# A change to a kernel

A Trainium2 kernel in Tile. Each change is traced through the code before it is run; then its result is given, and at the end why.

## The inputs

From the reference program:

~~~python
kernel_name = 'mk_decoder_postln_d4_seqx_r8_b645d0'
~~~

The reference program's inputs, by name, type and shape:

~~~text
x: float32 [4, 512, 128]
ctx_1024: float32 [4, 154, 128]
mask_BxSxS2_ik1: int32 [4, 512, 154]
mask_Bx1xSxS2_bk1: bool [4, 1, 512, 154]
L0_attn_Wq: float32 [128, 128]
L0_attn_bq: float32 [128]
L0_attn_Wk: float32 [128, 128]
L0_attn_bk: float32 [128]
L0_attn_Wv: float32 [128, 128]
L0_attn_bv: float32 [128]
L0_attn_Wo: float32 [128, 128]
L0_attn_bo: float32 [128]
L0_xattn_Wq: float32 [128, 128]
L0_xattn_bq: float32 [128]
L0_xattn_Wk: float32 [128, 128]
L0_xattn_bk: float32 [128]
L0_xattn_Wv: float32 [128, 128]
L0_xattn_bv: float32 [128]
L0_xattn_gamma: float32 [128]
L0_xattn_beta: float32 [128]
L0_ffn_w1_w: float32 [512, 128]
L0_ffn_w1_s: float32 [512]
L0_ffn_w2_w: float32 [512, 128]
L0_ffn_w2_s: float32 [512]
L0_ffn_h1_w: float32 [512, 512]
L0_ffn_h1_s: float32 [512]
L0_ffn_h2_w: float32 [512, 512]
L0_ffn_h2_s: float32 [512]
L0_ffn_w3_w: float32 [128, 512]
L0_ffn_w3_s: float32 [128]
L1_attn_W_in: float32 [128, 512]
L1_attn_conv_w: float32 [256, 4]
L1_attn_conv_b: float32 [256]
L1_attn_W_x: float32 [256, 40]
L1_attn_W_dt: float32 [8, 256]
L1_attn_b_dt: float32 [256]
L1_attn_A_log: float32 [256, 16]
L1_attn_D: float32 [256]
L1_attn_W_out: float32 [256, 128]
L1_xattn_Wq: float32 [128, 128]
L1_xattn_bq: float32 [128]
L1_xattn_Wk: float32 [128, 128]
L1_xattn_bk: float32 [128]
L1_xattn_Wv: float32 [128, 128]
L1_xattn_bv: float32 [128]
L1_xattn_Wo: float32 [128, 128]
L1_xattn_bo: float32 [128]
L1_ffn_w_q: float32 [128, 512]
L1_ffn_w_k: float32 [128, 512]
L1_ffn_w_gate: float32 [128, 64]
L1_ffn_value_experts: float32 [8, 8, 128, 64]
L1_ffn_output_experts: float32 [8, 8, 64, 128]
L2_attn_w_q: float32 [128, 1024]
L2_attn_w_kv: float32 [128, 1024]
L2_attn_w_o: float32 [1024, 128]
L2_attn_k_weights: float32 [1, 16, 1, 64]
L2_xattn_Wq: float32 [128, 128]
L2_xattn_bq: float32 [128]
L2_xattn_Wk: float32 [128, 128]
L2_xattn_bk: float32 [128]
L2_xattn_Wv: float32 [128, 128]
L2_xattn_bv: float32 [128]
L2_xattn_Wo: float32 [128, 128]
L2_xattn_bo: float32 [128]
L2_ffn_dw_kernel: float32 [128, 1, 3]
L2_ffn_dw_bias: float32 [128]
L2_ffn_pw_w: float32 [128, 128]
L2_ffn_pw_b: float32 [128]
L2_ffn_router_w: float32 [8, 128]
L2_ffn_router_b: float32 [8]
L2_ffn_expert_w: float32 [8, 128, 128]
L2_ffn_expert_b: float32 [8, 128]
L2_ffn_out_w: float32 [128, 128]
L2_ffn_out_b: float32 [128]
L2_ffn_norm_w: float32 [128]
L2_ffn_ff_down_w: float32 [32, 128]
L2_ffn_ff_down_b: float32 [32]
L2_ffn_ff_up_w: float32 [128, 32]
L2_ffn_ff_up_b: float32 [128]
L3_attn_W_down: float32 [128, 128]
L3_attn_tokeys: float32 [16, 8, 8]
L3_attn_toqueries: float32 [16, 8, 8]
L3_attn_tovalues: float32 [16, 8, 8]
L3_attn_W_unify: float32 [128, 128]
L3_attn_b_unify: float32 [128]
L3_xattn_Wq: float32 [128, 128]
L3_xattn_Wk: float32 [128, 128]
L3_xattn_Wv: float32 [128, 128]
L3_xattn_Wo: float32 [128, 128]
L3_ffn_shared_gate: float32 [128, 352]
L3_ffn_shared_up: float32 [128, 352]
L3_ffn_shared_down: float32 [352, 128]
L3_ffn_routed_gate: float32 [7, 128, 352]
L3_ffn_routed_up: float32 [7, 128, 352]
L3_ffn_routed_down: float32 [7, 352, 128]
L3_ffn_Wr: float32 [128, 7]
L3_ffn_routing_bias: float32 [7]
~~~

## The kernel

This version passes the check below. Parts that the changes do not touch are left out, as marked.

~~~python
# ... lines 1 to 5 stand in the diff
from concourse import mybir
from concourse._compat import with_exitstack
from concourse.masks import make_causal_mask, make_identity
F32 = mybir.dt.float32
BF16 = mybir.dt.bfloat16
U8 = mybir.dt.uint8
I32 = mybir.dt.int32
AF = mybir.ActivationFunctionType
ALU = mybir.AluOpType
AX = mybir.AxisListType
PE, ACT = mybir.EngineType.PE, mybir.EngineType.Activation
DVE, POOL = mybir.EngineType.DVE, mybir.EngineType.Pool
P = 128
B, S, D = 4, 512, 128
NT = S // P
H, DK = 16, 8
KC = 154
KR = KC - P
# ... lines 24 to 31 left out
def _rows(v):
    v = np.asarray(v).reshape(1, -1)
    return np.broadcast_to(v, (P, v.shape[1]))
def _cols(v):
    return np.asarray(v).reshape(-1, P).T
def _fold(w):
    w = np.asarray(w)
    return w.reshape(-1, P, w.shape[1]).transpose(1, 0, 2).reshape(P, -1)
def _tall(w):
    w = np.asarray(w)
    out = np.zeros((P, w.shape[1]), w.dtype)
    out[: w.shape[0]] = w
    return out
# ... lines 45 to 60 stand in the diff
    for h in range(H):
        out[h, :, h, :] = t[h].T
    return out.reshape(P, P)
def _rope_tables():
    freq = np.exp(np.arange(0, D, 2, dtype=np.float32) * np.float32(-np.log(10000.0) / D))
    ang = np.arange(S, dtype=np.float32)[:, None] * freq[None, :]
    return _fold(np.cos(ang).astype(np.float32)), _fold(np.sin(ang).astype(np.float32))
def _layer_params(name, p):
    if name == "L0_attn":
# ... lines 70 to 84 stand in the diff
            out |= dict(bo=_rows(p["bo"]))
        if "gamma" in p:
            out |= dict(gamma=_rows(p["gamma"]), beta=_rows(p["beta"]))
        return out
    if name == "L0_ffn":
        return dict(
            w1=p["w1_w"].T, w2=p["w2_w"].T, s1=_cols(p["w1_s"]), s2=_cols(p["w2_s"]),
            h1=_fold(p["h1_w"].T), h1s=_cols(p["h1_s"]), h2=_fold(p["h2_w"].T), h2s=_cols(p["h2_s"]),
            w3=_fold(p["w3_w"].T), s3=_rows(p["w3_s"]),
# ... lines 94 to 96 left out
        for at in (0, 64, 96):
# ... lines 98 to 108 left out
        return dict(wq=p["w_q"], wk=p["w_k"], wg=p["w_gate"], ve=ve, oe=oe)
    if name in ("L1_ffn", "L2_attn"):
        return dict(wq=p["w_q"], wkv=p["w_kv"], kw=_cols(p["k_weights"]), wo=_fold(p["w_o"]))
    if name == "L2_ffn":
        return dict(
            dwk=p["dw_kernel"].reshape(P, 3), dwb=_cols(p["dw_bias"]), pw=p["pw_w"].T, pwb=_cols(p["pw_b"]),
            rw=p["router_w"].T, rb=_rows(p["router_b"]),
            ew=p["expert_w"].transpose(2, 0, 1).reshape(P, -1), eb=_rows(p["expert_b"]),
            ow=p["out_w"].T, ob=_rows(p["out_b"]), nw=_rows(p["norm_w"]),
            dn=p["ff_down_w"].T, dnb=_tall(p["ff_down_b"].reshape(-1, 1)), up=_tall(p["ff_up_w"].T),
            upb=_rows(p["ff_up_b"]),
        )
# ... lines 121 to 127 stand in the diff
        gate = np.concatenate([p["shared_gate"][None], p["routed_gate"]]).transpose(1, 0, 2).reshape(P, -1)
        up = np.concatenate([p["shared_up"][None], p["routed_up"]]).transpose(1, 0, 2).reshape(P, -1)
        dn = np.concatenate([p["shared_down"][None], p["routed_down"]])
        full = np.zeros((8, 3 * P, P), dn.dtype)
        full[:, : dn.shape[1]] = dn
        dn = full.reshape(8, 3, P, P).transpose(2, 0, 1, 3).reshape(P, -1)
        return dict(wr=p["Wr"], rb=_rows(p["routing_bias"]), gate=gate, up=up, dn=dn)
# ... lines 135 to 142 left out
def decoder_kernel(ctx: ExitStack, tc: tile.TileContext, x, ctxT, mask1, mask3, packs, offsets, out, layers):
    nc = tc.nc
    PSUM = bass.MemoryType.PSUM
    const = ctx.enter_context(tc.tile_pool(name="const", bufs=1))
# ... lines 147 to 152 stand in the diff
            return
        if "close" in bank:
            bank.pop("close").close()
        stack = bank["close"] = ExitStack()
        bank["top"] = top
        for name in top:
            bank[name] = stack.enter_context(tc.tile_pool(name=f"ps_{name}", bufs=1, space=PSUM))
    for name, bufs in (("s", 2), ("y", 1), ("v", 1)):
        bank[name] = ctx.enter_context(tc.tile_pool(name=f"ps_{name}", bufs=bufs, space=PSUM))
    ctx.callback(lambda: bank["close"].close())
    def next_of(kind):
        names = ring[kind]
        n = turns[names] = turns.get(names, -1) + 1
        return names[n % len(names)]
    def psum2(name):
        at = next_of("s")
        return bank[at].tile([P, 2, 512], F32, tag=at, name=name)
    def psum_pair(name):
        at = next_of("p")
        if at == "yv":
# ... lines 173 to 180 stand in the diff
        return bank[at].tile([P, 512], dtype, tag=at, name=name)
    def psum_v(name, at="v"):
        return bank[at].tile([P, 512], F32, tag=at, name=name)
    xres = xpool.tile([P, B * NT, D], F32, tag="x", name="x_in")
    def load_x(b):
        nc.sync.dma_start(xres[:, b * NT : (b + 1) * NT, :], x[b].rearrange("(t p) d -> p t d", p=P))
    weights = {}
    def load_weights(i):
        name = layers[i]
# ... lines 190 to 202 stand in the diff
    mk3 = const.tile([P, B * NT, KC], U8, name="mk3")
    mk1 = const.tile([P, B * NT, KC], U8, name="mk1")
    nc.sync.dma_start(ctx_sb, ctxT.rearrange("b d k -> d b k"))
    nc.sync.dma_start(mk3, mask3.rearrange("b o (t p) k -> p (b o t) k", p=P))
    def load_mask1(side):
        with tc.tile_pool(name="mask_raw", bufs=1, side=side) as mp:
            raw = mp.tile([P, B * NT, KC], I32, name="raw")
            nc.sync.dma_start(raw, mask1.rearrange("b (t p) k -> p (b t) k", p=P))
            yield
            nc.vector.tensor_scalar(mk1, raw, 0.0, None, ALU.is_equal)
    ctx.enter_context(tc.manual_schedule(engines={PE, ACT, DVE, POOL}))
    ident = const.tile([P, P], F32, name="ident")
# ... lines 215 to 222 stand in the diff
    for e in range(8):
# ... lines 224 to 235 stand in the diff
    diagl = const.tile([P, 4], F32, name="diagl")
    nc.vector.tensor_reduce(diagl, ident.rearrange("p (g k) -> p g k", g=4)[:, :, :KR], AX.X, ALU.max)
    turn = [0]
    def evacuate(dst, src):
        turn[0] ^= 1
        if turn[0]:
            nc.scalar.copy(dst, src)
        else:
            nc.vector.tensor_copy(dst, src)
    def ln_stats(ys, n, tag):
        mv = small.tile([P, n, 2], F32, tag=f"mv{tag}", name=f"mv{tag}")
        for t in range(n):
            st = small.tile([P, 6], F32, tag="st", name="st")
# ... lines 249 to 266 left out
    def with_bias(b, rows, pool, cur, bufs=1):
        xs = cur["x"][:, b * NT : (b + 1) * NT, :]
        xb = pool.tile([P, NT, D], F32, tag="xb", name="xb", bufs=bufs)
        nc.gpsimd.tensor_tensor(xb, xs, rows[:, None, :].to_broadcast([P, NT, D]), ALU.add)
        return xb
    READY, TAIL, PIECE = "ready", "tail", "piece"
    class Room:
        def __init__(self, name, side):
            self.name, self.side, self.open = name, side, []
        def take(self, kind, bufs=2):
            stack = ExitStack()
            self.open.append(stack)
            return stack.enter_context(tc.tile_pool(name=f"{self.name}_{kind}", bufs=bufs, side=self.side))
# ... lines 280 to 308 stand in the diff
        return avs
    def divided(avs, o, j):
        pt = psum_a("pto")
        for qt in range(NT):
            nc.tensor.transpose(pt[:, qt * P : (qt + 1) * P], avs[:, qt * P : (qt + 1) * P], ident)
        ptv = pt.rearrange("p (t g k) -> p t g k", t=NT, g=4)
        rec = small.tile([P, NT, 4], F32, tag="rec", name="rec")
        nc.vector.reciprocal(rec, ptv[:, :, :, DK])
        nc.vector.tensor_tensor(
            o[:, :, 4 * j : 4 * j + 4, :], ptv[:, :, :, :DK], rec[:, :, :, None].to_broadcast([P, NT, 4, DK]), ALU.mult
        )
    def out_pieces(b, o, w, keep, cur, new, last, split=False):
# ... lines 321 to 340 left out
    def finish_pieces(b, ys, new, last, split=False):
# ... lines 342 to 354 left out
    class Agenda(dict):
# ... lines 356 to 359 left out
        def first(self, step, pieces):
            for i, f in enumerate(pieces):
                self.setdefault(step + i, []).insert(0, f)
        def run(self, step):
            for f in self.pop(step, []):
                f()
        def rest(self):
            while self:
                for f in self.pop(min(self)):
# ... lines 369 to 397 stand in the diff
            def values():
                pv = psum_a("pv")
                for kt in range(NT):
                    nc.tensor.matmul(
                        pv[:, kt * P : (kt + 1) * P], lhsT=src[:, kt * P : (kt + 1) * P], rhs=w["wv"],
                        start=True, stop=True,
                    )
                pvv = pv.rearrange("p (t h d) -> p t h d", t=NT, h=H)
                if "bv" in w:
                    bv = w["bv"].rearrange("p (h d) -> p h d", h=H)[:, None, :, :].to_broadcast([P, NT, H, DK])
                    nc.vector.tensor_tensor(m["v"][:, :, :, :DK], pvv, bv, ALU.add)
# ... lines 409 to 441 stand in the diff
            b, j = divmod(n, 4)
# ... lines 443 to 453 stand in the diff
                for r, st in enumerate(sts):
                    pT = work[0].tile([P, S], F32, tag="pT", name="pT", bufs=12)
                    nc.scalar.activation(pT, st, AF.Exp)
                    weights_of[s, 2 * gp + r] = pT
            return exps
        def sums(s, h):
            n, kt = divmod(s, NT)
            b, j = divmod(n, 4)
            m = made[b]
            if kt == 0 and h == 0:
                m["av"] = psum_v("av")
            part = slice(256 * h, 256 * h + 256)
            for g in range(4):
                nc.tensor.matmul(
                    m["av"][32 * g : 32 * g + 32, part], lhsT=m["v"][:, kt, 4 * j + g, :],
                    rhs=weights_of[s, g][:, part], start=(kt == 0 and h == 0), stop=(kt == NT - 1),
                    skip_group_check=True,
# ... lines 471 to 473 left out
            for g in range(4):
                weights_of.pop((s, g))
            if kt == NT - 1:
                avs = copied(m["av"], keep)
                at = s + LAG + 1
# ... lines 479 to 485 stand in the diff
        def step(s):
            a, v = s + LEAD, s - LAG
            for h in range(2):
                red = first(a, h) if a < steps else None
                exps = second(s, 1 - h) if 0 <= s < steps else None
                if red:
                    red()
                if exps:
# ... lines 494 to 508 stand in the diff
        for s in range(-LEAD, 0):
            step(s)
            yield PIECE
            for f in agenda.pop(s, []):
                f()
                yield PIECE
# ... lines 515 to 521 stand in the diff
            agenda.run(s)
            yield PIECE
        room.leave(2)
        yield TAIL
        yield from agenda.rest()
# ... lines 527 to 547 left out
    def l3_attn(w, cur, new, last, room):
        keep, pool = room.take("keep"), room.take("early")
        def source(b):
            xd = pool.tile([P, S], F32, tag="xd", name="xd", bufs=1)
            def down():
                pd = psum_a("xd")
                nc.tensor.matmul(pd, lhsT=w["wd"], rhs=cur["xT"][:, b, :], start=True, stop=True)
                evacuate(xd, pd)
            return xd, [down]
        yield from self_attention(w, source, DK ** -0.25, DK ** -0.25, room, keep, pool, cur, new, last)
# ... lines 558 to 572 stand in the diff
        def masks(b):
            bt = slice(b * NT, (b + 1) * NT)
            mq = pool.tile([P, NT, KC], BF16, tag="mq", name="mq")
            nc.vector.tensor_scalar(mq, mask[:, bt, :], 0.0, MASKED, ALU.not_equal, ALU.mult)
# ... lines 577 to 580 left out
            def turn_over(dst, of):
# ... lines 582 to 584 left out
                evacuate(dst, pt)
            def leftover():
                nc.gpsimd.memset(ml, 0.0)
                nc.gpsimd.tensor_copy(ml[:, :, :, :KR], mq[:, :, None, P:].to_broadcast([P, NT, 4, KR]))
            return [
                lambda: (turn_over(mT, lambda t: mq[:, t, :P]), leftover()),
                lambda: turn_over(mlT, lambda t: ml[:, t].rearrange("p g k -> p (g k)")),
            ]
        def prepare(b):
# ... lines 594 to 622 stand in the diff
                nc.tensor.matmul(pv[:, :P], lhsT=cb[:, :P], rhs=w["wv"], start=True, stop=True)
                for g in range(4):
                    nc.tensor.matmul(
                        pv[32 * g : 32 * g + KR, P : 2 * P], lhsT=cb[:, P:KC], rhs=w["wv"], start=True, stop=True,
                        skip_group_check=True,
                    )
                pm = pv[:, :P].rearrange("p (h d) -> p h d", d=DK)
                if "bv" in w:
                    nc.vector.tensor_tensor(m["v"][:, 0, :, :DK], pm, w["bv"].rearrange("p (h d) -> p h d", d=DK), ALU.add)
                else:
                    nc.vector.tensor_copy(m["v"][:, 0, :, :DK], pm)
                for g in range(4):
                    rows = slice(32 * g, 32 * g + KR)
                    of = pv[rows, P : 2 * P].rearrange("p (j g d) -> p j g d", g=4, d=DK)[:, :, g, :]
                    to = m["v2"][rows, :, g, :DK]
                    if "bv" in w:
                        bv = w["bv"][rows, :].rearrange("p (j g d) -> p j g d", g=4, d=DK)[:, :, g, :]
                        nc.vector.tensor_tensor(to, of, bv, ALU.add)
                    else:
# ... lines 642 to 649 stand in the diff
            scs, sts = [], []
            if a is not None:
                ma, ja = made[a // 4], a % 4
                for qp in range(2):
                    sc = psum2("scx")[:, :, : 2 * KC].rearrange("p r (i k) -> p r i k", k=KC)
                    scs.append(sc)
                    if mask is not None:
                        for r in range(2):
                            nc.tensor.matmul(
                                sc[:, r], lhsT=identb, rhs=ma["mq"][:, 2 * qp : 2 * qp + 2, :], start=True,
                                stop=False, skip_group_check=True,
                            )
            if n is not None:
                mn, jn = made[n // 4], n % 4
                sts = [psum_a("stx") for r in range(2)]
                if mask is not None:
                    for st in sts:
                        nc.tensor.matmul(st, lhsT=identb, rhs=mn["mT"], start=True, stop=False, skip_group_check=True)
# ... lines 668 to 689 stand in the diff
                pT = work[0].tile([P, S], F32, tag="pTx", name="pTx", bufs=8)
                nc.scalar.activation(pT, st, AF.Exp)
                weights_of[n, 2 * (1 - gp) + r] = pT
        def left(n):
            b, j = divmod(n, 4)
            m = made[b]
# ... lines 696 to 705 stand in the diff
        def sums(n):
            b, j = divmod(n, 4)
            av = made[b]["av"] = psum_v("avx")
            for g in range(4):
                nc.tensor.matmul(
                    av[32 * g : 32 * g + 32, :], lhsT=made[b]["v"][:, 0, 4 * j + g, :], rhs=weights_of.pop((n, g)),
                    start=True, stop=False, skip_group_check=True,
                )
        def more_sums(n):
# ... lines 715 to 735 left out
            if j == 3:
# ... lines 737 to 743 left out
                def outer():
                    applied(ys, zt, NT, *stats)
                    nc.gpsimd.tensor_tensor(ys, ys, w["gamma"][:, None, :].to_broadcast([P, NT, D]), ALU.mult)
                    nc.gpsimd.tensor_tensor(ys, ys, w["beta"][:, None, :].to_broadcast([P, NT, D]), ALU.add)
                    nc.gpsimd.tensor_tensor(ys, ys, xs, ALU.add)
                agenda.add(n + 2, [inner, outer] + finish_pieces(b, ys, new, last, split=True))
        def step(n):
            a = n + 2 if n + 2 < units else None
            now = n if 0 <= n < units else None
            half(a, now, 0)
# ... lines 754 to 760 stand in the diff
                yield PIECE
            half(a, now, 1)
            if 0 <= n - 1 < units:
# ... lines 764 to 769 stand in the diff
        yield PIECE
        for n in range(-2, 0):
            yield from step(n)
        yield READY
        work.append(room.take("work"))
        for n in range(units + 1):
            if n % 4 == 0 and n // 4 + 1 < B:
                (agenda.first if n else agenda.add)(n, prepare(n // 4 + 1))
            yield from step(n)
# ... lines 779 to 785 left out
        return cross_attention(w, cur, new, last, room, 1.0, shuffled=True)
# ... lines 787 to 801 left out
    class Causal:
# ... lines 803 to 805 left out
        def __init__(self, pool, room):
            self.ap, self.room, self.work = pool, room, None
            self.mask = pool.tile([P, P], BF16, name="cmaskb", bufs=1)
            make_causal_mask(nc, self.mask, MASKED)
            self.nm = {}
            self.pr = {}
            self.pT = {}
        def scores(self, u, part, q, k):
            sc = psum2("scc")
            for i, (qt, at) in enumerate(self.PARTS[part]):
                n = (qt + 1) * P
                for r in range(2):
                    rows = slice(64 * r, 64 * r + 64)
                    nc.tensor.matmul(
                        sc[:, r, at : at + n], lhsT=q[rows, qt * P : n], rhs=k[rows, :n], start=(i == 0), stop=False,
                        skip_group_check=True,
                    )
            for qt, at in self.PARTS[part]:
                for r in range(2):
                    nc.tensor.matmul(
                        sc[:, r, at + qt * P : at + (qt + 1) * P], lhsT=identb, rhs=self.mask, start=False, stop=True,
                        skip_group_check=True,
                    )
            nt = len(self.PARTS[part])
            nm = small.tile([P, 2, 2], F32, tag=f"nm{part}", name="nm")
# ... lines 831 to 833 left out
            def maxima():
                for i, (qt, at) in enumerate(self.PARTS[part]):
                    nc.vector.tensor_reduce(nm[:, i, :], sc[:, :, at : at + (qt + 1) * P], AX.X, ALU.max, negate=True)
            def exps():
                for i, (qt, at) in enumerate(self.PARTS[part]):
                    to = at + (qt + 1) * P
# ... lines 840 to 852 left out
        def turned(self, u, part):
            pt = psum2("ptc")
            for p in range(3):
                for kt, at in self.KEYS[part]:
                    for r in range(2):
                        for qt, of in sorted(self.PARTS[p]):
                            if qt >= kt:
                                to, lo = at + (qt - kt) * P, of + kt * P
# ... lines 861 to 867 left out
        def products(self, u, part, av, v, end=False):
            for kt, at in self.KEYS[part]:
                n = S - kt * P
                for r in range(2):
                    nc.tensor.matmul(
                        av[64 * r : 64 * r + 64, kt * P :], lhsT=v[:, kt, 64 * r : 64 * r + 64],
                        rhs=self.pT[u, part][:, r, at : at + n], start=(kt == 0), stop=end,
                        skip_group_check=True,
                    )
    def l1_ffn(w, cur, new, last, room):
        NH, NE, DH, NC = 8, 8, 64, 4
# ... lines 879 to 881 left out
        made, gates, yTs, oTs, gTs, waiting = {}, {}, {}, {}, {}, []
# ... lines 883 to 894 left out
        def gate(b):
            src = state_T[:, b, :]
# ... lines 897 to 913 left out
            def split():
                rest = gm.rearrange("p (t c r) e -> p t c (r e)", t=NT, c=NC)
                left = pool.tile([P, NT, NC, 2 * NE], F32, tag="left", name="left", bufs=1)
                for i in range(3):
                    part = pb[:, :, :, i, :]
# ... lines 919 to 932 left out
        def queries_keys(u):
            b, c = divmod(u, NC)
            src, cols = state_T[:, b, :], slice(c * P, (c + 1) * P)
# ... lines 936 to 944 left out
        def values(u, t):
            b, c = divmod(u, NC)
            src = state_T[:, b, :]
            ps = psum2("psve")
            for r in range(2):
                h = 2 * c + r
                nc.tensor.matmul(
                    ps[:, r, :], lhsT=src[:, t * P : (t + 1) * P], rhs=w["ve"][:, h * 512 : (h + 1) * 512],
                    start=True, stop=True,
                )
            tmp = pool.tile([P, 2, NE, DH], F32, tag="vtmp", name="vtmp")
            nc.vector.tensor_tensor(
                tmp, ps.rearrange("p r (e k) -> p r e k", e=NE),
                gates[b][0][:, t, 2 * c : 2 * c + 2, :, None].to_broadcast([P, 2, NE, DH]), ALU.mult,
            )
            of = nc.gpsimd if u else nc.vector
            of.tensor_tensor(tmp[:, :, :4], tmp[:, :, :4], tmp[:, :, 4:], ALU.add)
            of.tensor_tensor(tmp[:, :, :2], tmp[:, :, :2], tmp[:, :, 2:4], ALU.add)
            of.tensor_tensor(
                made[u][2][:, t, :].rearrange("p (r k) -> p r k", r=2), tmp[:, :, 0], tmp[:, :, 1], ALU.add
            )
        def gated(u, ee):
            b, c = divmod(u, NC)
            rows = slice(64 * (c % 2), 64 * (c % 2) + 64)
# ... lines 969 to 978 left out
        def project_next():
            if waiting and (len(waiting) > 1 or waiting[0] == (units - 1, 3)):
                project(*waiting.pop(0))
# ... lines 982 to 1103 left out
    def l2_attn(w, cur, new, last, room):
# ... lines 1105 to 1111 left out
        made, ypo, oTs = {}, {}, {}
        agenda = Agenda()
        state_x, state_T = cur["x"], cur["xT"]
        def queries_keys(u):
            b, c = divmod(u, NC)
            src, cols = state_T[:, b, :], slice(c * P, (c + 1) * P)
# ... lines 1118 to 1125 left out
        def values(u):
            b, c = divmod(u, NC)
            src, cols = state_T[:, b, :], slice(c * P, (c + 1) * P)
            ps = psum_t("psv")
            for t in range(NT):
                nc.tensor.matmul(
                    ps[:, t * P : (t + 1) * P], lhsT=src[:, t * P : (t + 1) * P], rhs=w["wkv"][:, cols],
                    start=True, stop=True,
                )
            v = pool.tile([P, NT, P], F32, tag="v", name="v", bufs=3)
            made[u].append(v)
            nc.vector.tensor_copy(v, ps.rearrange("p (t d) -> p t d", t=NT))
# ... lines 1138 to 1247 left out
        def hidden(b, of, to, wt, ws, tag, oo, rs=(0, 1), later=None):
# ... lines 1249 to 1290 left out
        mask = load_mask1("right" if room.side == "left" else "left")
# ... lines 1292 to 1333 left out
    def l2_ffn(w, cur, new, last, room):
        NE, HID = 8, 32
        steps = B * NT
        keep, pool = room.take("keep"), room.take("early")
        made, agenda, state_T = {}, Agenda(), cur["xT"]
# ... lines 1339 to 1431 left out
        def ends(b):
# ... lines 1433 to 1445 left out
            def scaled():
                for t in range(NT):
                    nc.vector.scalar_tensor_tensor(
                        hn[:, t, :], hp[:, t, :], ms[:, t : t + 1], w["nw"], ALU.mult, ALU.mult
                    )
                nc.gpsimd.tensor_tensor(xb, xb, hn, ALU.add)
# ... lines 1452 to 1486 left out
    def l3_ffn(w, cur, new, last, room):
        NE, HID, NCH = 8, 352, 3
# ... lines 1489 to 1493 left out
        def routed(b):
            src = xT[:, b, :]
# ... lines 1496 to 1523 left out
        def gated(b, e, c):
            src = xT[:, b, :]
# ... lines 1526 to 1567 left out
        steps = B * NE * NCH
# ... lines 1569 to 1588 left out
    def l1_attn(w, cur, new, last, room):
        NS, R, NQ = 16, 8, 2
        steps = NS // NQ
# ... lines 1592 to 1608 left out
        made = {}
        early, late = Agenda(), Agenda()
        def prepare(b):
            src = state_T[:, b, :]
# ... lines 1613 to 1643 left out
            def exponentials(c):
# ... lines 1645 to 1649 left out
                bias = w["bdt"][:, c : c + 1]
# ... lines 1651 to 1715 left out
        def summed(g, c):
# ... lines 1717 to 1720 left out
            for i in range(NQ):
                n = j * NQ + i
                nc.tensor.matmul(
                    m["acc"][c], lhsT=ident, rhs=m["h", j][c][:, i, :], start=(n == 0), stop=(n == NS - 1),
                    skip_group_check=True,
                )
        def outputs(b):
# ... lines 1728 to 1736 left out
            def projected():
                yp = psum_a("yps")
                yps.append(yp)
                for t in range(NT):
                    for c in range(2):
                        nc.tensor.matmul(
                            yp[:, t * P : (t + 1) * P], lhsT=yt[:, c, t * P : (t + 1) * P], rhs=wout[:, c, :],
                            start=(c == 0), stop=(c == 1),
                        )
# ... lines 1746 to 1773 left out
        for g in range(total + 1):
# ... lines 1775 to 1793 left out
            if j == 0 and b >= 1:
                late.run(g)
                pieces = outputs(b - 1)
# ... lines 1797 to 1815 left out
        dict(s=("s",), t=SINGLE, a=SINGLE), dict(s=("s",), t=SINGLE + ("y",), a=SINGLE + ("y",)),
        dict(t=SINGLE, a=SINGLE),
    ]
    FORWARD = [
        dict(p=("s",), t=SINGLE, a=SINGLE), dict(p=("s", "s", "yv"), t=SINGLE, a=SINGLE), dict(p=("s",), t=SINGLE, a=SINGLE),
# ... lines 1821 to 1833 left out
    class Layer:
        def __init__(self, i, cur):
            name = layers[i]
            self.new, self.rings = {}, RINGS.get(name, ATTENTION)
            side = "left" if i % 2 == 0 else "right"
            self.gen = run[name](weights[name], cur, self.new, i == len(layers) - 1, Room(f"l{i}", side))
        def go(self, phase):
            ring.clear()
            ring.update(self.rings[phase])
            return next(self.gen, TAIL) == PIECE
# ... lines 1844 to 1851 left out
    if "L0_ffn" not in layers:
        for _ in load_mask1("left"):
            pass
    if layers[0] in THIRD:
        banks(("s3",))
    layer = Layer(0, cur)
    while layer.go(0):
        pass
    for i, name in enumerate(layers):
# ... lines 1861 to 1867 stand in the diff
        if not last:
# ... lines 1869 to 1876 stand in the diff
            banks(SINGLE)
        after = None if last else Layer(i + 1, layer.new)
        ended, begun = False, last
        pattern = "" if last else ORDER.get(layers[i + 1], "")
        for who in chain(pattern, cycle("ABB")):
            if ended and begun:
                break
            if who == "A":
                ended = ended or not layer.go(2)
# ... lines 1886 to 1890 left out
        layer = after
def kernel(**inputs):
# ... lines 1893 to 1900 left out
    offsets = {}
# ... lines 1902 to 1904 left out
        at, offsets[name] = 0, {}
# ... lines 1906 to 1921 left out
~~~

## The check

Each version is built for the chip and then run in the instruction-level simulator with its race detector on. The run must end, and the outputs must be finite and agree with the reference within bounds. A version can fail by a data race, a semaphore race, a deadlock, NaN or inf, wrong values, a read of memory that it has not written, or a refusal by the build. The simulator fills memory that was never written with NaN and refuses most reads of bytes that still belong to an earlier tile. Tile gives a tile its slot at its first write; tiles of one tag take their slots in the order in which the code first writes them, while other ready work may be reordered; a deadlock over slots is found when the kernel is built.

## Change 1, to the kernel above

~~~diff
--- before.py
+++ after.py
@@ -1,5 +1,5 @@
 from contextlib import ExitStack
-from itertools import chain, cycle
+from itertools import chain, count, cycle
 import numpy as np
 import concourse.bass as bass
 import concourse.tile as tile
@@ -45,16 +45,9 @@
 def _heads(w):
     w = np.asarray(w)
     n = w.shape[0]
-    return w.reshape(n, 4, 4, DK).transpose(0, 2, 1, 3).reshape(n, P)
-def _slot(j):
-    return DK * ((j + 1) % 4)
-def _head_bias(b, extra=0.0):
-    v = np.asarray(b).reshape(4, 4, DK)
-    out = np.zeros((4, 4, 32), np.float32)
-    for j in range(4):
-        out[j, :, DK * j : DK * j + DK] = v[j]
-        out[j, :, _slot(j)] = extra
-    return out.reshape(4, P).T
+    return w.reshape(n, 8, 2, DK).transpose(0, 2, 3, 1).reshape(n, P)
+def _head_bias(b):
+    return _heads(np.asarray(b).reshape(1, -1)).T
 def _block_diag(t):
     t = np.asarray(t)
     out = np.zeros((H, DK, H, DK), t.dtype)
@@ -70,15 +63,13 @@
         cos, sin = _rope_tables()
         return dict(
             cos=cos, sin=sin,
-            wq=_heads(p["Wq"].T), wk=_heads(p["Wk"].T), bq=_head_bias(p["bq"]), bk=_head_bias(p["bk"], 1.0),
+            wq=_heads(p["Wq"].T), wk=_heads(p["Wk"].T), bq=_head_bias(p["bq"]), bk=_head_bias(p["bk"]),
             wv=p["Wv"].T, bv=_rows(p["bv"]), wo=p["Wo"].T, bo=_rows(p["bo"]),
         )
     if name.endswith("xattn"):
         out = dict(wq=_heads(p["Wq"].T), wk=_heads(p["Wk"].T), wv=p["Wv"].T)
         if "bq" in p:
-            out |= dict(bq=_head_bias(p["bq"]), bk=_head_bias(p["bk"], 1.0), bv=_rows(p["bv"]))
-        else:
-            out |= dict(bk=_head_bias(np.zeros(P, np.float32), 1.0))
+            out |= dict(bq=_head_bias(p["bq"]), bk=_head_bias(p["bk"]), bv=_rows(p["bv"]))
         if "Wo" in p:
             out |= dict(wo=p["Wo"].T)
         if "bo" in p:
@@ -121,7 +112,6 @@
     if name == "L3_attn":
         return dict(
             wd=p["W_down"], wq=_heads(_block_diag(p["toqueries"])), wk=_heads(_block_diag(p["tokeys"])),
-            bk=_head_bias(np.zeros(P, np.float32), 1.0),
             wv=_block_diag(p["tovalues"]), wo=p["W_unify"], bo=_rows(p["b_unify"]),
         )
     if name == "L3_ffn":
@@ -147,6 +137,7 @@
     wpool = ctx.enter_context(tc.tile_pool(name="wpool", bufs=2))
     xpool = ctx.enter_context(tc.tile_pool(name="xpool", bufs=2))
     small = ctx.enter_context(tc.tile_pool(name="small", bufs=6))
+    dram = ctx.enter_context(tc.tile_pool(name="dram", bufs=2, space=bass.MemoryType.DRAM))
     bank, ring, turns = {}, {}, {}
     def banks(top):
         if bank.get("top") == top:
@@ -173,8 +164,8 @@
             return [bank[k].tile([P, 512], F32, tag=k, name=name + k) for k in "yv"]
         t = bank[at].tile([P, 2, 512], F32, tag=at, name=name)
         return [t[:, 0, :], t[:, 1, :]]
-    def psum_t(name, shape=(P, 512), dtype=F32):
-        at = next_of("t")
+    def psum_t(name, shape=(P, 512), dtype=F32, kind="t"):
+        at = next_of(kind)
         return bank[at].tile(list(shape), dtype, tag=at, name=name)
     def psum_a(name, dtype=F32):
         at = next_of("a")
@@ -190,13 +181,15 @@
         n = packs[name].shape[1]
         large = name.endswith("ffn")
         w = wpool.tile([P, WMAX[large]], F32, tag=f"w{large}", name=f"w_{name}", bufs=1 if large else 2)
+        weights[name] = {k: w[:, a : a + m] for k, (a, m) in offsets[name].items()}
+        weights[name]["spare"] = w[:, n:]
         for at in range(0, n, 2048):
             to = min(n, at + 2048)
             nc.sync.dma_start(w[:, at:to], packs[name][:, at:to])
-        weights[name] = {k: w[:, a : a + m] for k, (a, m) in offsets[name].items()}
-        weights[name]["spare"] = w[:, n:]
+            yield
     load_x(0)
-    load_weights(0)
+    for _ in load_weights(0):
+        pass
     for b in range(1, B):
         load_x(b)
     ctx_sb = const.tile([P, B, KC], F32, name="ctx_sb")
@@ -215,8 +208,6 @@
     make_identity(nc, ident)
     mhalf = const.tile([P, 4], F32, name="mhalf")
     nc.vector.memset(mhalf, -0.5)
-    nothing = const.tile([P, 4], F32, name="nothing")
-    nc.vector.memset(nothing, 0.0)
     eps5 = const.tile([P, 4], F32, name="eps5")
     nc.vector.memset(eps5, 1.0e-5)
     order = const.tile([P, 8], F32, name="order")
@@ -224,12 +215,8 @@
         nc.vector.memset(order[:, e : e + 1], float(8 - e))
     identb = const.tile([P, P], BF16, name="identb")
     nc.vector.tensor_copy(identb, ident)
-    diag = const.tile([P, 4], F32, name="diag")
-    nc.vector.tensor_reduce(diag, ident.rearrange("p (g k) -> p g k", g=4), AX.X, ALU.max)
-    some = const.tile([P, 4, 4], F32, name="some")
-    nc.vector.tensor_reduce(some, ident.rearrange("p (g j k) -> p j g k", g=4, j=4), AX.X, ALU.max)
-    member = const.tile([P, 4], F32, name="member")
-    nc.vector.tensor_reduce(member, some, AX.X, ALU.max)
+    halves = const.tile([P, 2], BF16, name="halves")
+    nc.vector.tensor_reduce(halves, ident.rearrange("p (r k) -> p r k", r=2), AX.X, ALU.max)
     shifts = const.tile([P, len(LOG1P_T)], F32, name="shifts")
     for i, (_, shift, _) in enumerate(LOG1P_T):
         nc.vector.memset(shifts[:, i : i + 1], shift)
@@ -280,29 +267,74 @@
         def leave(self, n=None):
             for _ in range(len(self.open) if n is None else n):
                 self.open.pop().close()
-    ALL_ROWS = 32
-    def projected(w, rhs, n, pool, name):
-        pj = psum_a("ps_proj")
-        nc.tensor.matmul(pj[:, :n], lhsT=w, rhs=rhs, start=True, stop=True)
-        raw = pool.tile([P, n], F32, tag=name, name=name, bufs=1)
-        nc.scalar.copy(raw, pj[:, :n])
-        return raw
-    def copy_of(dst, raw, scales, bias, j):
-        bias = nothing if bias is None else bias
-        nc.gpsimd.tensor_scalar(
-            dst[:, j, :], raw, scales[:, j : j + 1], bias[:, j : j + 1], ALU.mult, ALU.add
-        )
     def scaled(what, scale, pool, name):
         if scale == 1.0:
             return what
-        t = pool.tile([P, 4], F32, name=name, bufs=1)
+        t = pool.tile([P, 1], F32, name=name, bufs=1)
         nc.vector.tensor_scalar(t, what, scale, None, ALU.mult)
         return t
-    def link_maxima(nm, qT, j):
-        pm = psum_a("pmx")
-        for qt in range(NT):
-            nc.tensor.transpose(pm[:, qt * P : (qt + 1) * P], nm[:, qt].rearrange("p g k -> p (g k)"), ident)
-        nc.vector.tensor_tensor(qT[:, j, :], qT[:, j, :], pm, ALU.add)
+    Q_PART, K_PART, AT = (0, 0, 1, 1, 0, 2), (0, 1, 0, 1, 2, 0), (0, 8, 16, 24, 48, 56)
+    SLOT = 32
+    class Operands:
+        def __init__(self, pool, keys):
+            self.pool, self.keys = pool, keys
+            self.q = [pool.tile([P, 8, S], BF16, name=f"qP{i}", bufs=1) for i in range(2)]
+            self.k = [pool.tile([P, 8, keys], BF16, name=f"kP{i}", bufs=1) for i in range(2)]
+            self.nm = [pool.tile([P, 4 * NT, 64], BF16, name=f"nmP{i}", bufs=1) for i in range(2)]
+            self.top = {}
+        def clear(self, i):
+            for t in (self.q[i], self.k[i]):
+                for at in (SLOT, 64 + SLOT):
+                    nc.gpsimd.memset(t[at : at + 16, :, :], 0.0)
+            for at in (SLOT, 64 + SLOT):
+                nc.gpsimd.memset(self.k[i][at : at + 3, :, :], 1.0)
+            nc.gpsimd.memset(self.nm[i], 0.0)
+        def again(self, i):
+            for at in (SLOT, 64 + SLOT):
+                nc.gpsimd.memset(self.q[i][at : at + 3, :, :], 0.0)
+        def fill(self, dst, order, w, rhs, n, scale, bias, name):
+            pj = psum_a("ps_proj")
+            nc.tensor.matmul(pj[:, :n], lhsT=w, rhs=rhs, start=True, stop=True)
+            raw = self.pool.tile([P, n], F32, tag=f"raw{name}", name="raw", bufs=1)
+            if bias is None:
+                nc.scalar.activation(raw, pj[:, :n], AF.Copy, scale=scale)
+            else:
+                nc.scalar.activation(raw, pj[:, :n], AF.Identity, bias=bias, scale=scale)
+            part = self.pool.tile([P, 3, n], BF16, tag=f"part{name}", name="part", bufs=1)
+            nc.gpsimd.tensor_copy(part[:, 0, :], raw)
+            nc.gpsimd.tensor_tensor(raw, raw, part[:, 0, :], ALU.subtract)
+            nc.gpsimd.tensor_copy(part[:, 1, :], raw)
+            nc.gpsimd.tensor_tensor(part[:, 2, :], raw, part[:, 1, :], ALU.subtract)
+            far = dram.tile([3, P, n], BF16, tag=f"far{name}{n}", name="far")
+            for i in range(3):
+                nc.sync.dma_start(far[i], part[:, i, :])
+            for i in range(3):
+                for of, at in zip(order, AT):
+                    for r in range(2):
+                        if of == i:
+                            nc.sync.dma_start(
+                                dst[64 * r + at : 64 * r + at + DK, :, :],
+                                far[i, 64 * r : 64 * r + 64, :].rearrange("(k p) c -> k p c", k=DK),
+                            )
+        def maxima(self, n):
+            if n not in self.top:
+                self.top[n] = small.tile([P, NT, 4], F32, tag="top", name="top")
+            return self.top[n]
+        def split_maxima(self, n):
+            top = self.top.pop(n).rearrange("p t g -> p (t g)")
+            to = [self.nm[n % 2][:, :, SLOT + i] for i in range(3)]
+            nc.gpsimd.tensor_copy(to[0], top)
+            nc.gpsimd.tensor_tensor(top, top, to[0], ALU.subtract)
+            nc.gpsimd.tensor_copy(to[1], top)
+            nc.gpsimd.tensor_tensor(to[2], top, to[1], ALU.subtract)
+        def link_maxima(self, n):
+            pm = psum_t("pmx", (P, 2, S), BF16, "a")
+            nm = self.nm[n % 2].rearrange("p (t g) k -> p t (g k)", t=NT)
+            for i in range(2):
+                for qt in range(NT):
+                    nc.tensor.transpose(pm[:, i, qt * P : (qt + 1) * P], nm[:, qt, i * P : (i + 1) * P], identb)
+            q = self.q[n // 4 % 2][:, 2 * (n % 4) : 2 * (n % 4) + 2, :]
+            nc.vector.tensor_tensor(q, q, pm, ALU.add)
     def copied(av, keep):
         avs = keep.tile([P, S], F32, tag="avs", name="avs", bufs=1)
         nc.scalar.copy(avs, av)
@@ -369,29 +401,25 @@
                     f()
                     yield PIECE
     def head_buffers(pool, tiles):
-        nmbuf, vbuf = [pool.tile([P, NT, 4, 32], F32, name=f"nmbuf{i}", bufs=1) for i in range(4)], []
+        vbuf = []
         for i in range(2):
             vbuf.append(pool.tile([P, tiles, H, 32], F32, name=f"vbuf{i}", bufs=1))
-        def clear(j):
-            nc.gpsimd.memset(nmbuf[j], 0.0)
         def fill(i):
             nc.gpsimd.memset(vbuf[i], 0.0)
             nc.gpsimd.memset(vbuf[i][:, :, :, DK : DK + 1], 1.0)
-        return nmbuf, vbuf, clear, fill
+        return vbuf, fill
     def self_attention(w, source, q_scale, k_scale, room, keep, pool, cur, new, last):
-        LEAD, LAG = 5, 2
+        LEAD, LAG = 6, 2
         bqs = scaled(w["bq"], q_scale, pool, "bqs") if "bq" in w else None
-        q_scales = scaled(member, q_scale, pool, "q_scales")
-        k_scales = scaled(member, k_scale, pool, "k_scales")
-        nmbuf, vbuf, clear, fill = head_buffers(pool, NT)
-        clear(0)
+        ops = Operands(pool, S)
+        vbuf, fill = head_buffers(pool, NT)
+        ops.clear(0)
         made = {}
         agenda = Agenda()
         def prepare(b):
             src, pieces = source(b)
             m = made[b] = {
-                "qT": pool.tile([P, 4, S], F32, tag="qT", name="qT"),
-                "kT": pool.tile([P, 4, S], F32, tag="kT", name="kT"),
+                "q": ops.q[b % 2], "k": ops.k[b % 2],
                 "v": vbuf[b % 2],
                 "o": keep.tile([P, NT, H, DK], F32, tag="o", name="o", bufs=1),
             }
@@ -409,33 +437,29 @@
                 else:
                     nc.vector.tensor_copy(m["v"][:, :, :, :DK], pvv)
             def queries():
-                m["q"] = projected(w["wq"], src, S, pool, "q_raw")
-                copy_of(m["qT"], m["q"], q_scales, bqs, 0)
+                if b == 1:
+                    ops.clear(1)
+                elif b:
+                    ops.again(b % 2)
+                ops.fill(m["q"], Q_PART, w["wq"], src, S, q_scale, bqs, "")
             def keys():
-                m["k"] = projected(w["wk"], src, S, pool, "k_raw")
-                copy_of(m["kT"], m["k"], k_scales, w["bk"], 0)
-            def copies(j):
-                if b == 0:
-                    clear(j)
-                copy_of(m["qT"], m["q"], q_scales, bqs, j)
-                copy_of(m["kT"], m["k"], k_scales, w["bk"], j)
+                ops.fill(m["k"], K_PART, w["wk"], src, S, k_scale, w.get("bk"), "")
             t = 16 * b
-            at = [(t - 12, pieces[:-1]), (t - 10, pieces[-1:]), (t - 8, [queries, keys]), (t - 2, [values])]
-            return at + [(t - 8 + 4 * j, [lambda j=j: copies(j)]) for j in range(1, 4)]
+            return [
+                (t - 16, pieces[:-1]), (t - 14, pieces[-1:]), (t - 13, [queries]), (t - 11, [keys]), (t - 3, [values])
+            ]
         def first(a, gp):
             n, qt = divmod(a, NT)
             b, j = divmod(n, 4)
-            m, nm = made[b], nmbuf[j]
+            m, top = made[b], ops.maxima(n)
             sc = psum2("sc")
             for r in range(2):
-                at = 32 * (2 * gp + r)
+                rows = slice(64 * r, 64 * r + 64)
                 nc.tensor.matmul(
-                    sc[:, r, :], lhsT=m["qT"][at : at + ALL_ROWS, j, qt * P : (qt + 1) * P],
-                    rhs=m["kT"][at : at + ALL_ROWS, j, :], start=True, stop=True,
-                )
-            return lambda: nc.vector.tensor_reduce(
-                nm[:, qt, 2 * gp : 2 * gp + 2, _slot(j)], sc, AX.X, ALU.max, negate=True
-            )
+                    sc[:, r, :], lhsT=m["q"][rows, 2 * j + gp, qt * P : (qt + 1) * P],
+                    rhs=m["k"][rows, 2 * j + gp, :], start=True, stop=True,
+                )
+            return lambda: nc.vector.tensor_reduce(top[:, qt, 2 * gp : 2 * gp + 2], sc, AX.X, ALU.max, negate=True)
         weights_of, work = {}, []
         def second(s, gp):
             n, kt = divmod(s, NT)
@@ -443,11 +467,11 @@
             m = made[b]
             sts = []
             for r in range(2):
-                at = 32 * (2 * gp + r)
+                rows = slice(64 * r, 64 * r + 64)
                 st = psum_a("st")
                 nc.tensor.matmul(
-                    st, lhsT=m["kT"][at : at + ALL_ROWS, j, kt * P : (kt + 1) * P],
-                    rhs=m["qT"][at : at + ALL_ROWS, j, :], start=True, stop=True,
+                    st, lhsT=m["k"][rows, 2 * j + gp, kt * P : (kt + 1) * P], rhs=m["q"][rows, 2 * j + gp, :],
+                    start=True, stop=True,
                 )
                 sts.append(st)
             def exps():
@@ -479,7 +503,7 @@
                 agenda.add(at, [lambda: divided(avs, m["o"], j)])
                 if j == 3:
                     pieces = out_pieces(b, m["o"], w, keep, cur, new, last, split=True)
-                    gaps = (1, 4, 5, 6, 9) if b < B - 1 else range(1, 6)
+                    gaps = (2, 5, 6, 7, 10) if b < B - 1 else range(1, 6)
                     for gap, f in zip(gaps, pieces, strict=True):
                         agenda.add(at + gap, [f])
         steps = 16 * B
@@ -494,15 +518,15 @@
                     exps()
                 if 0 <= v < steps:
                     sums(v, h)
-                if h == 0:
-                    if a >= NT and a % NT == 0 and a <= steps:
-                        n = a // NT - 1
-                        link_maxima(nmbuf[n % 4], made[n // 4]["qT"], n % 4)
+                if h == 0 and a % NT == 1 and NT < a <= steps + 1:
+                    ops.link_maxima(a // NT - 1)
+            if a % NT == NT - 1 and 0 <= a < steps:
+                ops.split_maxima(a // NT)
         for at, fs in prepare(0):
             agenda.add(at, fs)
         agenda.add(-LEAD, [lambda: fill(0)])
         agenda.add(0, [lambda: fill(1)])
-        for s in range(-12, -LEAD):
+        for s in range(-16, -LEAD):
             for f in agenda.pop(s, []):
                 f()
                 yield PIECE
@@ -515,7 +539,7 @@
         yield READY
         work.append(room.take("work"))
         for s in range(steps + LAG):
-            if s % 16 == 4 and s // 16 + 1 < B:
+            if s % 16 == 0 and s // 16 + 1 < B:
                 for at, fs in prepare(s // 16 + 1):
                     agenda.add(at, fs)
             step(s)
@@ -558,15 +582,15 @@
     def cross_attention(w, cur, new, last, room, scale, mask=None, shuffled=False):
         keep, pool = room.take("keep"), room.take("early")
         bqs = scaled(w["bq"], scale, pool, "bqs") if "bq" in w else None
-        q_scales = scaled(member, scale, pool, "q_scales")
-        nmbuf, vbuf, clear, fill_values = head_buffers(pool, 1)
-        kls = [pool.tile([P, 4, 4, 32], F32, name=f"kl{i}", bufs=1) for i in range(2)]
+        ops = Operands(pool, KC)
+        vbuf, fill_values = head_buffers(pool, 1)
+        kls = [pool.tile([P, 8, 2, 32], BF16, name=f"kl{i}", bufs=1) for i in range(2)]
         v2s = [pool.tile([P, 4, 4, 32], F32, name=f"v2{i}", bufs=1) for i in range(2)]
         def fill(i):
             fill_values(i)
             nc.gpsimd.memset(v2s[i], 0.0)
             nc.gpsimd.tensor_copy(v2s[i][:, :, :, DK], diagl[:, None, :].to_broadcast([P, 4, 4]))
-        clear(0)
+        ops.clear(0)
         made = {}
         agenda = Agenda()
         units = 4 * B
@@ -594,29 +618,28 @@
             src = cur["xT"][:, b, :]
             cb = ctx_sb[:, b, :]
             m = made[b] = {
-                "qT": pool.tile([P, 4, S], F32, tag="qT", name="qT"),
-                "kT": pool.tile([P, 4, KC], F32, tag="kT", name="kT"),
+                "q": ops.q[b % 2], "k": ops.k[b % 2],
                 "kl": kls[b % 2], "v": vbuf[b % 2], "v2": v2s[b % 2],
             }
             if shuffled:
                 m["zt"] = keep.tile([P, NT, D], F32, tag="zt", name="zt")
             else:
                 m["o"] = keep.tile([P, NT, H, DK], F32, tag="o", name="o")
-            def heads(j):
-                if j == 0:
-                    m["k"] = projected(w["wk"], cb, KC, pool, "k_raw")
-                    m["q"] = projected(w["wq"], src, S, pool, "q_raw")
-                copy_of(m["kT"], m["k"], member, w["bk"], j)
-                copy_of(m["qT"], m["q"], q_scales, bqs, j)
-                if b < 2 and j == 0:
+            def queries():
+                if b == 1:
+                    ops.clear(1)
+                ops.fill(m["q"], Q_PART, w["wq"], src, S, scale, bqs, "q")
+                if b > 1:
+                    ops.again(b % 2)
+            def keys():
+                ops.fill(m["k"], K_PART, w["wk"], cb, KC, 1.0, w.get("bk"), "k")
+                if b < 2:
                     nc.gpsimd.memset(m["kl"], 0.0)
-                if b == 0 and j > 0:
-                    clear(j)
-                if b < 2 and j == 1:
                     fill(b)
+            def last_keys():
                 nc.gpsimd.tensor_tensor(
-                    m["kl"][:, j, :, :KR], m["kT"][:, j, None, P:].to_broadcast([P, 4, KR]),
-                    diag[:, :, None].to_broadcast([P, 4, KR]), ALU.mult,
+                    m["kl"][:, :, :, :KR], m["k"][:, :, None, P:].to_broadcast([P, 8, 2, KR]),
+                    halves[:, None, :, None].to_broadcast([P, 8, 2, KR]), ALU.mult,
                 )
             def values():
                 pv = psum_a("pvx")
@@ -642,8 +665,7 @@
                         nc.vector.tensor_copy(to, of)
             more = masks(b) if mask is not None else [lambda: None] * 2
             return [
-                lambda: heads(0), lambda: (heads(1), more[0]()), lambda: (heads(2), more[1](), values()),
-                lambda: heads(3),
+                lambda: (queries(), keys()), lambda: (more[0](), last_keys()), lambda: (more[1](), values()),
             ]
         weights_of, work = {}, []
         def half(a, n, gp):
@@ -668,22 +690,22 @@
             for qt in range(NT):
                 for r in range(2):
                     if a is not None:
-                        rows = slice(32 * (2 * gp + r), 32 * (2 * gp + r) + ALL_ROWS)
+                        rows = slice(64 * r, 64 * r + 64)
                         nc.tensor.matmul(
-                            scs[qt // 2][:, r, qt % 2, :], lhsT=ma["qT"][rows, ja, qt * P : (qt + 1) * P],
-                            rhs=ma["kT"][rows, ja, :], start=(mask is None), stop=True, skip_group_check=True,
+                            scs[qt // 2][:, r, qt % 2, :], lhsT=ma["q"][rows, 2 * ja + gp, qt * P : (qt + 1) * P],
+                            rhs=ma["k"][rows, 2 * ja + gp, :], start=(mask is None), stop=True,
+                            skip_group_check=True,
                         )
                 for r in range(2):
                     if n is not None and qt == 0:
-                        g = 2 * (1 - gp) + r
-                        rows = slice(32 * g, 32 * g + ALL_ROWS)
+                        rows, p = slice(64 * r, 64 * r + 64), 2 * jn + 1 - gp
                         nc.tensor.matmul(
-                            sts[r], lhsT=mn["kT"][rows, jn, :P], rhs=mn["qT"][rows, jn, :],
+                            sts[r], lhsT=mn["k"][rows, p, :P], rhs=mn["q"][rows, p, :],
                             start=(mask is None), stop=True, skip_group_check=True,
                         )
             for qp, sc in enumerate(scs):
                 nc.vector.tensor_reduce(
-                    nmbuf[ja][:, 2 * qp : 2 * qp + 2, 2 * gp : 2 * gp + 2, _slot(ja)].rearrange("p i r -> p r i"),
+                    ops.maxima(a)[:, 2 * qp : 2 * qp + 2, 2 * gp : 2 * gp + 2].rearrange("p i r -> p r i"),
                     sc, AX.X, ALU.max, negate=True,
                 )
             for r, st in enumerate(sts):
@@ -696,10 +718,11 @@
             sl = psum_a("sl")
             if mask is not None:
                 nc.tensor.matmul(sl, lhsT=identb, rhs=m["mlT"], start=True, stop=False, skip_group_check=True)
-            nc.tensor.matmul(
-                sl, lhsT=m["kl"][:, j].rearrange("p g k -> p (g k)"), rhs=m["qT"][:, j, :],
-                start=(mask is None), stop=True, skip_group_check=True,
-            )
+            for gp in range(2):
+                nc.tensor.matmul(
+                    sl[64 * gp : 64 * gp + 64, :], lhsT=m["kl"][:, 2 * j + gp].rearrange("p r k -> p (r k)"),
+                    rhs=m["q"][:, 2 * j + gp, :], start=(mask is None), stop=True, skip_group_check=True,
+                )
             pL = work[0].tile([P, S], F32, tag="pL", name="pL", bufs=2)
             nc.scalar.activation(pL, sl, AF.Exp)
             weights_of[n, 4] = pL
@@ -754,7 +777,7 @@
             if 0 <= n - 1 < units:
                 sums(n - 1)
             if 0 <= n + 1 < units:
-                link_maxima(nmbuf[(n + 1) % 4], made[(n + 1) // 4]["qT"], (n + 1) % 4)
+                ops.link_maxima(n + 1)
             yield PIECE
             for f in agenda.pop(n, []):
                 f()
@@ -764,6 +787,8 @@
                 more_sums(n - 1)
             if now is not None:
                 left(n)
+            if a is not None:
+                ops.split_maxima(a)
             yield PIECE
         agenda.add(-3, prepare(0))
         agenda.run(-3)
@@ -1861,7 +1886,8 @@
         last = i == len(layers) - 1
         cur["aside"] = []
         if not last:
-            load_weights(i + 1)
+            loads = load_weights(i + 1)
+            next(loads)
             if layers[i + 1] == "L2_ffn":
                 cur["aside"] += split_bias(weights[layers[i + 1]])
         layer.new["x"] = xpool.tile([P, B * NT, D], F32, tag="x", name=f"x{i}")
@@ -1869,8 +1895,14 @@
             layer.new["xT"] = xpool.tile([P, B, S], F32, tag="xT", name=f"xT{i}")
         if name in THIRD:
             banks(("s3",))
-        while layer.go(1):
-            pass
+        for n in count(1):
+            if not layer.go(1):
+                break
+            if n % 3 == 0 and not last:
+                next(loads, None)
+        if not last:
+            for _ in loads:
+                pass
         for f in cur["aside"]:
             f()
         if not last and layers[i + 1] not in THIRD:
~~~

### Trace

1. The diff, hunk by hunk:
   - Imports gain `count`.
   - `_heads` and `_head_bias` change the column order; `_slot` and the `bk` extras go.
   - A DRAM pool `dram` (bufs 2) is added, and `psum_t` takes `kind`.
   - `load_weights` becomes a generator with one yield per 2048 columns.
   - `nothing`, `diag`, `member` go; `halves` [P,2] BF16 comes.
   - `projected`, `copy_of` and the old `link_maxima` go. Class `Operands` comes, with `q`, `k` and `nm` in two BF16 buffers each, `top`, `far`, and the tags `raw*`, `part*`.
   - `head_buffers` loses `nmbuf` and its `clear`.
   - `self_attention` gets LEAD 6, new agenda times, and split and link steps.
   - `cross_attention` gets three preparation pieces, `kl` [P,8,2,32], a two-matmul `left`, and split and link steps.
   - The layer loop draws weight loads during phase 1.

2. Head order. `reshape(n, 8, 2, DK).transpose(0, 2, 3, 1)` gives column 64r + 8d + pair, for head 2*pair + r. `far[i, 64 * r : 64 * r + 64, :].rearrange("(k p) c -> k p c", k=DK)` gives k = d and p = pair, shape [8, 8, n]. The destination `dst[64*r+at : +8, :, :]` is [8, 8, n]. Scores use pair 2j+gp and half r, so the head is 4j+2gp+r = 4j+g, which matches `m["v"][:, kt, 4 * j + g, :]`. The order agrees.

3. Rows of a 64-row half. AT 0, 8, 16, 24, 48, 56 covers 0..31 and 48..63. `clear` covers 32..47, then sets k rows 32..34 to 1. The part pairs are (0,0), (0,1), (1,0), (1,1), (0,2), (2,0), the leading terms of a three-way split. Every contracted row of q and k has a writer: `clear(0)` comes first for buffer 0, and `clear(1)` precedes the `fill` of batch 1 for buffer 1. No gap in q or k.

4. Ordering through DRAM. `nc.sync.dma_start(far[i], part[:, i, :])` precedes a read of the same bytes. The Trainium skill's DMA page says the same queue does not order two DMAs, and that only the completion semaphore does. `far` is a pool tile, so the dependence is tracked and a wait is generated. Closed.

5. Legality. `pm` is [P, 2, 512] BF16, 2048 bytes, one bank. The transposes take BF16 `nm` and BF16 `identb`, in unit-step runs of 128. The Trainium skill's PSUM page says such a transpose never accumulates and lands correctly for even aligned runs. The vector add reads one PSUM operand and writes SBUF. GpSimd memsets start at partitions 32 and 96 in SBUF, and no GpSimd operand is in PSUM. `halves` is a max into BF16 of values 0 and 1; no sum is accumulated there.

6. Maxima layout. `split_maxima` writes `self.nm[n % 2][:, :, SLOT + i]`, columns 32, 33, 34 of each of the 16 groups of 64. `link_maxima` reads `nm[:, qt, i * P : (i + 1) * P]`, all 128 columns, so 61 of every 64 columns must come from another writer. The only one is `nc.gpsimd.memset(self.nm[i], 0.0)` inside `clear(i)`. Is `clear(i)` issued before the first link that uses nm[i]?

7. Self-attention, buffer 0. `ops.clear(0)` runs at the start. Unit 0 splits at a = 3 and links at a = 5, s = -1. Covered.

8. Self-attention, buffer 1. It is used from unit n = 1, since the index is n % 2 and not the batch. The split of unit 1 comes when a % 4 == 3 and a // 4 == 1, so a = 7, s = 1. The link comes at a = 9 (9 % 4 == 1, 9 // 4 - 1 = 1), s = 3, inside `step(3)`. `clear(1)` is called from `queries` only `if b == 1`. With t = 16 that piece has agenda step t - 13 = 3, and the loop runs `step(s)` before `agenda.run(s)`. So the memset is issued after the transposes of unit 1. At s = 3 only columns 32..34 of each group of nm[1] are written.

9. Could another line clear nm[1]? `Operands` is new, so unchanged left-out lines cannot call its `clear`. The printed additions call `ops.clear(0)` at the start and `ops.clear(1)` for b == 1. `Operands.__init__` only creates tiles. The old version had `clear(j)` in `copies(j)` for b == 0, issued before unit j was linked, and that call is removed. No line covers it.

10. Cross-attention has the same index. `step(-1)` has a = 1 and ends with `ops.split_maxima(1)`, into nm[1]. `step(0)` calls `ops.link_maxima(1)` before the `agenda.pop(n, [])` loop. Batch 1's `queries`, with `ops.clear(1)`, is added at step 0 and comes out of that pop. Again the read precedes the memset.

11. Can scheduling move the memset earlier? PE and Pool are under `manual_schedule`, and dependences follow code order. A memset traced after the transposes is a later write to the same tile, which must wait for those reads. The order is fixed on every schedule.

12. Consequence. The transposes take 61 of 64 columns that hold either the NaN fill or bytes of an earlier owner. `nc.vector.tensor_tensor(q, q, pm, ALU.add)` would then spread this to all 128 rows of pairs 2 and 3 of q. The bad read is the first event; NaN would be its effect.

13. Remaining places. In cross-attention `again` for batch b+1 falls at step 4b, before its first scores at step 4b+2, and its link is at 4b+3. In self-attention `again` is at t-13 and scores start at t-6, while the last use of that buffer is s = t-17. `values` at t-3 overwrites vbuf last read by sums at s = t-15. Closed.

14. Weight loading. `weights[name]` is set before the first yield, and the remaining chunks are issued before `for f in cur["aside"]`. Whether `split_bias` itself issues a read of an unloaded chunk at its call stands in left-out lines, so it carries no weight.

15. Forecast. The certain fault is the read of nm[1] by unit 1's link before `clear(1)`, in self- and cross-attention alike. It should be met as a read of never-written or stale memory; NaN on the way is the nearest alternative naming.

Verdict before the run: it reads memory that it has not written, or goes out of bounds (chance of passing: 4 in 100).

### Result

The version produced NaN or inf.

~~~text
NonfiniteError: pmx_414 has 124928 nan elements, 95.3125%
~~~

## Trying a fix

Steps 8 and 10 found this: unit 1 links `nm[1]` before batch 1 calls `ops.clear(1)`. `pmx_414` holds 128 x 2 x 512 = 131072 elements, and 124928 NaN is 61/64, or 95.3125%: the 61 unwritten columns per group of 64 counted in step 6.

~~~diff
--- before.py
+++ after.py
@@ -283,4 +283,6 @@
             self.nm = [pool.tile([P, 4 * NT, 64], BF16, name=f"nmP{i}", bufs=1) for i in range(2)]
             self.top = {}
+            for t in self.nm:
+                nc.gpsimd.memset(t, 0.0)
         def clear(self, i):
             for t in (self.q[i], self.k[i]):
@@ -289,5 +291,4 @@
             for at in (SLOT, 64 + SLOT):
                 nc.gpsimd.memset(self.k[i][at : at + 3, :, :], 1.0)
-            nc.gpsimd.memset(self.nm[i], 0.0)
         def again(self, i):
             for at in (SLOT, 64 + SLOT):
~~~

`Operands.__init__` now zeroes both `nm` buffers before any split or link, in both attention forms; only columns 32 to 34 change later, so zeros elsewhere persist. No tile is added. The new first write of `nm[1]` comes earlier but in the same pool, so a slot deadlock is unlikely. A second fault hidden behind the NaN, likely in the masked layers, the narrow splits or the staged weight loads, is the main remaining risk. Chance of passing: 80 in 100.

The patched version passed the check.

The passing run confirms that clearing both `nm` tiles before their first links removes the NaN; it was not run on a chip. The patch cures the fault. Its price is that the memset of `nm[1]` is no longer deferred to batch 1: it stands ahead of the setup memsets on Pool. Memsets placed beside `ops.clear(0)` in both attention functions would serve too. The run did not test the two hunks apart.

## Why change 1 failed

Every column that a full-width transpose reads needs an earlier writer in code order where, as here, the whole transposed output is then read. That comes from the code and from the check's NaN fill. Before the change, `clear(j)` for j = 1 to 3 ran at step 4j − 8 in `self_attention` and in `heads(j)` at step j − 3 in `cross_attention`, each before unit j linked, at 4j − 1 and j − 1.

On a chip, leftover bytes would be added to real query rows by `nc.vector.tensor_tensor(q, q, pm, ALU.add)`. That follows from the code; not run.

The trace in hindsight. Steps 8 and 10 decided the case, and they hold. Step 15 ranked "a read of never-written or stale memory" first; the run reported NaN, which it had named as the nearest alternative.

Step 12 is false in "to all 128 rows of pairs 2 and 3 of q": 2 × 61 = 122 rows receive it, and 6 rows get the written maxima.

The exact share of NaN settles step 12's doubt between fill and earlier bytes in favour of the NaN fill. Step 14 left `split_bias` open, because its lines are left out; the patched version keeps the staged loads and passes. It also keeps the transfers through `far` of step 4, and its pass settles nothing about them on a chip.

To carry over. When per-unit buffers are merged into two that alternate by unit, check that the one-time clear of each comes before its first unit's full-width read. Look closely where the clear follows a different index, such as the batch: that is sound only if it still comes first.
